# A change to a kernel

A Trainium2 kernel in raw Bass. Each change is traced through the code before it is run; then its result is given, and at the end why.

## The inputs

From the reference program:

~~~python
kernel_name = 'mk_seq_preln_d1_jaxref_r8_9670b2'
~~~

The reference program's inputs, by name, type and shape:

~~~text
L0_attn_x: float32 [16, 256, 128]
L0_attn_Wq: float32 [128, 128]
L0_attn_Wk: float32 [128, 128]
L0_attn_Wv: float32 [128, 128]
L0_attn_Wo: float32 [128, 128]
L0_ffn_Wqkv: float32 [6, 128, 3072]
L0_ffn_q_scale: float32 [6, 64]
L0_ffn_k_scale: float32 [6, 64]
L0_ffn_Wo: float32 [6, 1024, 128]
L0_ffn_ln_g: float32 [6, 128]
L0_ffn_ln_b: float32 [6, 128]
L0_ffn_W1: float32 [6, 128, 682]
L0_ffn_b1: float32 [6, 682]
L0_ffn_W2: float32 [6, 341, 128]
L0_ffn_b2: float32 [6, 128]
~~~

## The kernel

This version passes the check below. Parts that the changes do not touch are left out, as marked.

~~~python
from contextlib import ExitStack
import math
import concourse.bass as bass
from concourse import mybir
F32 = mybir.dt.float32
BF16 = mybir.dt.bfloat16
ALU = mybir.AluOpType
ACT = mybir.ActivationFunctionType
AX = mybir.AxisListType
P = 128
SEQS, SEQ, DIM = 16, 256, 128
TILES = SEQ // P
HA, DA = 16, 8
DEPTH, HEADS, DH = 6, 16, 64
INNER = HEADS * DH
# ... lines 16 to 27 left out
TABLE_SET = "natural_log_exp_and_others"
def need(eng, sem, value):
    if isinstance(value, int) and value <= 0:
        return
    eng.wait_ge(sem, value)
def need_apart(eng, idle, sem, value):
    need(eng, sem, value)
    eng.sem_inc(idle, 1)
def build(nc, x_in, wq_t, wk_t, wv_t, wo_t, wqkv, q_scale, k_scale, wo2, ln_g, ln_b, w1, b1, w2, b2,
          c_ident, c_winmask, c_causal, c_headmask, c_rot, out):
    with ExitStack() as ctx:
        def sb(name, shape, dt=F32):
            return ctx.enter_context(nc.sbuf_tensor(name, shape, dt))
# ... lines 41 to 43 left out
        xres = sb("xres", [P, SEQS * TILES, DIM])
        x1 = sb("x1", [P, SEQS * TILES, DIM])
# ... lines 46 to 53 left out
        Wqkv = sb("Wqkv", [P, 3 * INNER])
# ... lines 55 to 65 left out
        AQ = [area1[:, 2, :], sb("AQb", [P, 2048])[:, :]]
# ... lines 67 to 85 left out
        xn = sb("xn", [P, TILES, DIM])
        xnT = sb("xnT", [P, SEQ])
        G = sb("G", [P, NF, SEQ])
# ... lines 89 to 95 stand in the diff
        lw = sb("lw", [P, 6, TILES])
        statsb = sb("statsb", [P, TILES, 6])
# ... lines 98 to 112 left out
        V = [a.rearrange("p (t n) -> p t n", t=TILES) for a in (area2[:, 2048:4096], area5[:, :])]
# ... lines 114 to 117 left out
        names = ("d_x d_x2 d_wa d_wap d_rot d_c d_wq d_wk d_wv d_qks d_wo d_ln d_ff d_out i_const i_zero i_pad i_dve i_pool i_sp i_guess i_pe d_id d_wav d_hm "
                 "a_lnc a_lnr a_lnn a_xh a_xt a_xe a_qk a_qe a_ke a_km a_v a_ve a_s a_mx a_e a_t a_te "
                 "a_pv a_oe a_rc a_mu a_td i_slot a_on a_wo a_x1 b_lnc b_lnr b_lnn "
# ... lines 121 to 127 stand in the diff
         a_pv, a_oe, a_rc, a_mu, a_td, i_slot, a_on, a_wo, a_x1, b_lnc, b_lnr, b_lnn,
# ... lines 129 to 135 stand in the diff
        TR = [ps[:, 6, :], ps[:, 7, :]]
        N_CONST = 2
# ... lines 138 to 168 left out
            return (P0k[:, k, :, 0:P], P0k[:, k, :, P:SEQ], P1k[:, k, :, :])[int(b[1])]
        def block_seen(b):
# ... lines 171 to 185 stand in the diff
            return len(order) * n + order.index(x) + 1
        def upto(n):
            return min(n, UNITS - 1) if isinstance(n, int) else n
        def stack_steps(eng, step, lags):
# ... lines 190 to 201 left out
        def layer_of(u, lag, layer):
            return layer - 1 if isinstance(u, int) and u < lag else layer
        def place(h):
            return (h % 2) * PAIRS + h // 2
        def unit(u, back):
            if isinstance(u, int):
                k = (u - back) % SEQS * TILES
                return slice(k, k + TILES)
            return bass.ds((u - back) * TILES, TILES)
        @block.sync
        def _(sp):
# ... lines 213 to 266 left out
            def step(n, u, par, live, layer):
                now, one, two, three = live
                first = isinstance(u, int) and u == 0 and 0 < layer < DEPTH
# ... lines 270 to 292 left out
        def _(pool):
# ... lines 294 to 329 left out
            def make_sines(l):
# ... lines 331 to 333 left out
                for j in range(2):
                    sc = qks[:, j, :].unsqueeze(1).broadcast_to([P, TILES, DH])
                    pool.tensor_tensor(tab[:, :, j, 0:h], rot[:, :, 2 * j + 1, 0:h], sc[:, :, h:DH],
                                       ALU.mult).then_inc(s_tab, 1)
                    pool.tensor_tensor(tab[:, :, j, h:DH], rot[:, :, 2 * j + 1, h:DH], sc[:, :, 0:h],
                                       ALU.mult).then_inc(s_tab, 1)
                pool.wait_ge(s_tab, 6 * l + 6)
            def stage_x(n, u):
                need(pool, s_xt, n)
                need_apart(pool, i_pool, s_x, n + 1)
                pool.tensor_copy(xst[:, :, :], xres[:, unit(u, 0), :]).then_inc(s_st, 1)
            def keep_x2(n, u, last):
# ... lines 346 to 355 stand in the diff
                q4 = QH[:, col].rearrange("p (h d) -> p h d", d=DH)
# ... lines 357 to 363 stand in the diff
                T = 2 * n + t
                col = slice(j * INNER, (j + 1) * INNER)
# ... lines 366 to 378 stand in the diff
                p3 = Pr[:, t, :].rearrange("p (h k) -> p h k", h=HEADS)
                pool.tensor_tensor(p3, p3, lsum[:, 1, :].unsqueeze(2).broadcast_to([P, HEADS, 2 * WIN]),
                                   ALU.mult).then_inc(s_pn, 1)
            def step(n, u, par, live, layer):
                now, one, two, three = live
# ... lines 384 to 421 stand in the diff
                act.activation(w[:, 1, :], m[:, :, 1], ACT.Ln, bias=eps_c).then_inc(lsem, 1)
                need(act, lsem, 2 * n + 1)
                act.activation(w[:, 2, :], w[:, 1, :], ACT.Exp, bias=guess_c, scale=-0.5).then_inc(lsem, 1)
# ... lines 425 to 449 left out
            def a_step(n, par, head, mid, tail):
# ... lines 451 to 463 left out
                if mid:
                    need(act, a_t, NBLK * (n - 1))
                    if isinstance(n, int) and n == 1:
# ... lines 467 to 473 stand in the diff
                    a_evac(n - 1, "02")
# ... lines 475 to 490 left out
            def x_evac(n, par):
# ... lines 492 to 494 left out
                act.activation(xsT[h:DIM, par, 1:SEQ + 1], home("x")[h:DIM, 0:SEQ], ACT.Copy).then_inc(s_xe, 1)
            def exps(n, t):
                need(act, s_sub, 4 * n + 2 * t + 2)
                act.activation(Pr[:, t, :], Pr[:, t, :], ACT.Exp).then_inc(s_exp, 1)
            def gelus(n, c):
                m = FCH[c][1]
                need(act, s_h, 3 * n + c + 1)
                act.activation(G[0:m, c, :], home(f"h{c}")[0:m, SEQ:2 * SEQ], ACT.Gelu,
                               bias=b1s[0:m, 1, c:c + 1]).then_inc(s_gl, 1)
# ... lines 504 to 516 stand in the diff
            def squares(n, t, j):
                col = slice(j * INNER, (j + 1) * INNER)
                need(act, (s_hq, s_hk)[j], 4 * n + 2 * t + 2)
                act.activation(SQ[:, col], QH[:, col], ACT.Square).then_inc((s_sqq, s_sqk)[j], 1)
            def norm_guess(n, t):
                T = 2 * n + t
                need(act, s_fl, T + 1)
                act.activation(ss[:, 2, :], ss[:, 1, :], ACT.Ln).then_inc(s_lg, 1)
                need(act, s_lg, T + 1)
                act.activation(ss[:, 3 + t, :], ss[:, 2, :], ACT.Exp, bias=guess_c, scale=-0.5).then_inc(s_iv, 1)
            def v_evac(n, part, par):
                t, h = int(part[0]), int(part[1])
                need(act, s_pv, nth(n, PARTS["V"], part))
                act.activation(V[par][:, t, 512 * h:512 * h + 512], home("V" + part), ACT.Copy).then_inc(s_ve, 1)
            def turn_evac(n, x):
# ... lines 532 to 534 left out
                if x[0] == "k":
                    at = slice(WIN + P * t, WIN + P * t + P)
                    act.activation(kT[:, 4 * g:4 * g + 4, at], tr, ACT.Copy).then_inc(s_te, 1)
                else:
                    if x == "q10":
# ... lines 540 to 552 stand in the diff
                need(act, s_o, 2 * n + g + 1)
                c = 4 * g + 2 * b
                act.activation(oT[:, c:c + 2, :], ps[:, VALUE_HOME[g][b], :].rearrange("p (c n) -> p c n", c=2),
                               ACT.Copy).then_inc(s_oe, 1)
            def xn_evac(n, layer):
                need(act, s_xn, n + 1)
                act.wait_ge(d_ln, 32 * (layer + 1))
# ... lines 560 to 643 stand in the diff
            def moments(n, chain, src, st, m):
# ... lines 645 to 647 left out
                need_apart(dve, i_dve, chain, 2 * n + 1)
# ... lines 649 to 651 left out
            def newton(n, rsem, nsem, m, w):
                need(dve, rsem, 2 * n + 2)
                z, sq, y = w[:, 2, :], w[:, 3, :], w[:, 4, :]
                dve.tensor_tensor(sq, z, z, ALU.mult).then_inc(nsem, 1)
# ... lines 656 to 703 left out
            def a_step(n, par, head, mid, tail):
# ... lines 705 to 742 left out
                if isinstance(n, int) and n == 0:
                    dve.wait_ge(d_x2, 16)
            attention_steps(dve, a_step)
            a_gather(SEQS - 1)
# ... lines 747 to 758 stand in the diff
            def soft_sum(n, t):
                T = 2 * n + t
                need(dve, s_exp, T + 1)
                dve.tensor_reduce(lsum[:, 0, :], Pr[:, t, :].rearrange("p (h k) -> p h k", h=HEADS), AX.X, ALU.add).then_inc(s_sum, 1)
                need(dve, s_sum, T + 1)
                need(dve, s_pn, T)
                dve.reciprocal(lsum[:, 1, :], lsum[:, 0, :]).then_inc(s_rl, 1)
            def turn(n, t):
                T = 2 * n + t
                need(dve, s_pn, T + 1)
                dve.transpose(PTr[t][:, :, :, :].rearrange("p b h i -> p h b i"), Pr[:, t, :]).then_inc(s_T, 1)
            def gated(n, c):
                m = FCH[c][1]
                need(dve, s_gl, 3 * n + c + 1)
                dve.scalar_tensor_tensor(H[0:m, c, :], home(f"h{c}")[0:m, 0:SEQ], b1s[0:m, 0, c:c + 1],
                                         G[0:m, c, :], ALU.add, ALU.mult).then_inc(s_g, 1)
            def sum_q(n, t):
                T = 2 * n + t
                need(dve, s_sqq, T + 1)
                dve.tensor_reduce(ss[:, 0, 0:HEADS], SQ[:, 0:INNER].rearrange("p (h d) -> p h d", d=DH), AX.X, ALU.add).then_inc(s_rq, 1)
            def sum_k(n, t):
                T = 2 * n + t
                need(dve, s_sqk, T + 1)
                dve.tensor_reduce(ss[:, 0, HEADS:], SQ[:, INNER:].rearrange("p (h d) -> p h d", d=DH), AX.X, ALU.add).then_inc(s_rk, 1)
            def floor_norms(n, t):
                T = 2 * n + t
                need(dve, s_rq, T + 1)
                need(dve, s_rk, T + 1)
                dve.tensor_scalar(ss[:, 1, :], ss[:, 0, :], NORM_FLOOR * NORM_FLOOR, None, ALU.max, ALU.max,
                                  accum_out=junk[:, :]).then_inc(s_fl, 1)
                dve.tensor_scalar(small[:, t, 0, :], ss[:, 0, :], NORM_FLOOR * NORM_FLOOR, None, ALU.max).then_inc(s_nw, 1)
# ... lines 790 to 796 stand in the diff
                dve.wait_ge(s_nw, 4 * T + 2)
                dve.tensor_tensor(w, w, z, ALU.mult).then_inc(s_nw, 1)
                dve.wait_ge(s_nw, 4 * T + 3)
                dve.scalar_tensor_tensor(y, w, NEWTON, z, ALU.subtract, ALU.mult, reverse0=True).then_inc(s_nw, 1)
            def load_cosines(l):
                dve.wait_ge(s_tab, 6 * l + 2)
                dve.tensor_copy(cosp, ctab[:, :, :, :]).then_inc(s_ct, 1)
                dve.wait_ge(s_ct, l + 1)
# ... lines 805 to 829 stand in the diff
            def shifted(t):
                return x2s[:, t, 0:3:2, :]
            def x2_moments(n):
# ... lines 833 to 836 left out
                last.then_inc(s_lnc, 1)
# ... lines 838 to 852 left out
            def layer_norm(n):
                y = lnp[:, 1, :]
                dve.wait_ge(s_lnn, 4 * n + 4)
                for t in range(TILES):
                    last = dve.scalar_tensor_tensor(xn[:, t, :].rearrange("p (a e) -> p a e", a=2), shifted(t), mv[:, t, 0:1],
# ... lines 858 to 860 left out
            def step(n, u, par, live, layer):
                now, one, two, three = live
                begin = isinstance(n, int) and n == 0
                if now:
                    if isinstance(u, int) and u == 0:
                        load_cosines(layer)
                    if begin:
# ... lines 868 to 928 stand in the diff
            def a_turn(n, mid):
# ... lines 930 to 984 left out
            def a_output(n):
# ... lines 986 to 992 left out
            def a_step(n, par, head, mid, tail):
                old = 1 - par
# ... lines 995 to 1067 left out
                    a_scores(n, 6, par)
            pe.wait_ge(d_id, 16)
# ... lines 1070 to 1096 stand in the diff
                              W1[:, half * FF + f0:half * FF + f0 + m], xnT[:, :], start=True, stop=True)
                last.then_inc(s_h, 1)
            def project(n, kind, part, par):
                t, h = int(part[0]), int(part[1])
                at, done = (("Q", s_pq), ("K", s_pk), ("V", s_pv))[("Q", "K", "V").index(kind)]
                w0 = ("Q", "K", "V").index(kind) * INNER + 512 * h
                mm(home(kind + part), xsT[:, par, t * P:(t + 1) * P], Wqkv[:, w0:w0 + 512],
                   start=True, stop=True).then_inc(done, 1)
# ... lines 1105 to 1125 left out
            def turn(n, x):
                j, t, g = "qk".index(x[0]), int(x[1]), int(x[2])
                for c in range(4):
                    at = j * INNER + g * 512 + c * P
                    last = tp(home(x)[:, c * P:(c + 1) * P], AQ[t][:, at:at + P], ident[:, :])
# ... lines 1131 to 1138 stand in the diff
                        for k in range(2):
                            half = slice(DH * k, DH * k + DH)
                            last = mm(ps[32 * w:32 * w + 32, SCORE_HOME[k], 2 * WIN * c:2 * WIN * (c + 1)],
                                      qT[half, c, 32 * w:32 * w + 32], kT[half, c, k0:k0 + 2 * WIN],
                                      start=False, stop=True, skip_group_check=True)
# ... lines 1144 to 1150 stand in the diff
                        last = mm(home("y")[:, t * P:(t + 1) * P], H[0:k, c, t * P:(t + 1) * P], W2[0:k, c, :],
                                  start=(c == 0), stop=(c == NF - 1))
                last.then_inc(s_y, 1)
            def step(n, u, par, live, layer):
                now, one, two, three = live
                old = 1 - par
                static = isinstance(u, int)
                first = static and u == 0
                begin = isinstance(n, int) and n == 0
                loaded = 16 * (layer + 1)
                if begin:
                    pe.wait_ge(a_oe, SEQS)
# ... lines 1163 to 1278 stand in the diff
    f = np.float32
# ... lines 1280 to 1290 left out
    half = np.arange(0, DH, 2, dtype=f)
# ... lines 1292 to 1324 left out
~~~

## The check

Each version is built for the chip and then run in the instruction-level simulator with its race detector on. The run must end, and the outputs must be finite and agree with the reference within bounds. A version can fail by a data race, a semaphore race, a deadlock, NaN or inf, wrong values, a read of memory that it has not written, or a refusal by the build. The simulator fills memory that was never written with NaN and refuses most reads of bytes that still belong to an earlier tile.

## Change 1, to the kernel above

~~~diff
--- before.py
+++ after.py
@@ -89,7 +89,6 @@
         H = sb("H", [P, NF, SEQ])
         ss = sb("ss", [P, 5, 2 * HEADS])
         mx = sb("mx", [P, HEADS])
-        inv0 = sb("inv0", [P, 2 * HEADS])
         lsum = sb("lsum", [P, 2, HEADS])
         stats = sb("stats", [P, TILES, 6])
         mv = sb("mv", [P, TILES, 2])
@@ -121,7 +120,7 @@
                  "s_x s_st s_xt s_xe s_pq s_pk s_pv s_sqq s_sqk s_rq s_rk s_fl s_lg s_iv s_nw s_hq s_hk "
                  "s_aq s_ak s_bq s_bk s_rot s_tr s_te s_mk s_sc s_mx s_sub s_exp s_sum s_rl s_pn s_T "
                  "s_o s_oe s_ve s_wo s_r1 d_sh s_lnc s_lnr s_lnn s_ln s_xn s_xne s_h s_gl s_g s_y s_xc "
-                 "s_tab s_ct s_nq s_nk s_n0 s_half d_bd0 d_bd1")
+                 "s_tab s_ct s_nq s_nk s_n0 s_half d_wv1 d_bd0 d_bd1")
         S = {n: sem(n) for n in names.split()}
         (d_x, d_x2, d_wa, d_wap, d_rot, d_c, d_wq, d_wk, d_wv, d_qks, d_wo, d_ln, d_ff, d_out, i_const, i_zero, i_pad, i_dve, i_pool, i_sp, i_guess, i_pe, d_id, d_wav, d_hm,
          a_lnc, a_lnr, a_lnn, a_xh, a_xt, a_xe, a_qk, a_qe, a_ke, a_km, a_v, a_ve, a_s, a_mx, a_e, a_t, a_te,
@@ -129,7 +128,7 @@
          s_x, s_st, s_xt, s_xe, s_pq, s_pk, s_pv, s_sqq, s_sqk, s_rq, s_rk, s_fl, s_lg, s_iv, s_nw, s_hq, s_hk,
          s_aq, s_ak, s_bq, s_bk, s_rot, s_tr, s_te, s_mk, s_sc, s_mx, s_sub, s_exp, s_sum, s_rl, s_pn, s_T,
          s_o, s_oe, s_ve, s_wo, s_r1, d_sh, s_lnc, s_lnr, s_lnn, s_ln, s_xn, s_xne, s_h, s_gl, s_g, s_y, s_xc,
-         s_tab, s_ct, s_nq, s_nk, s_n0, s_half, d_bd0, d_bd1) = [S[n] for n in names.split()]
+         s_tab, s_ct, s_nq, s_nk, s_n0, s_half, d_wv1, d_bd0, d_bd1) = [S[n] for n in names.split()]
         cosp = ps[:, 2, 0:SEQ].rearrange("p (t j d) -> p t j d", t=TILES, j=2)
         small = ps[:, 2, SEQ:SEQ + 192].rearrange("p (t a h) -> p t a h", t=TILES, a=3)
         lnp = ps[:, 2, 448:452].rearrange("p (a t) -> p a t", t=TILES)
@@ -171,15 +170,17 @@
             return TURN[b].rearrange("p (h q) -> p h q", h=4)
         UNITS = DEPTH * SEQS
         STATIC = 4
-        HOME = {"x": 1, "xn": 1, "h0": 4, "h1": 0, "h2": 7, "y": 4, "out": 7,
-                "Q00": 0, "Q01": 1, "Q10": 0, "Q11": 4, "K00": 6, "K01": 5, "K10": 0, "K11": 7,
-                "V00": 4, "V01": 3, "V10": 1, "V11": 7,
-                "q00": 5, "q01": 4, "q10": 4, "q11": 4, "k00": 1, "k01": 4, "k10": 0, "k11": 5}
-        SCORE_HOME = (6, 3)
-        VALUE_HOME = ((3, 7), (5, 0))
-        PARTS = {"Q": ("01", "00", "10", "11"), "K": ("01", "00", "11", "10"), "V": ("10", "00", "11", "01")}
-        TURNS = ("q00", "q01", "k00", "k01", "q10", "q11", "k10", "k11")
-        EVICTED = ("q01", "q00", "k00", "k01", "q10", "k10", "k11", "q11")
+        HOME = {"x": 1, "xn": 7, "h0": 7, "h1": 0, "h2": 3, "y": 3, "out": 6,
+                "Q00": 0, "Q01": 1, "Q10": 7, "Q11": 4, "K00": 3, "K01": 0, "K10": 6, "K11": 4,
+                "V00": 5, "V01": 0, "V10": 7, "V11": 6,
+                "q00": 6, "q01": 6, "q10": 6, "q11": 6, "k00": 0, "k01": 7, "k10": 1, "k11": 1}
+        SCORE_HOME = (5, 4)
+        VALUE_HOME = ((7, 0), (7, 1))
+        PARTS = {"Q": ("00", "01", "10", "11"), "K": ("00", "01", "11", "10"), "V": ("00", "10", "11", "01")}
+        TURNS = ("k01", "q01", "k00", "q00", "k10", "q10", "k11", "q11")
+        EVICTED = ("k01", "q01", "k00", "q00", "q10", "k10", "k11", "q11")
+        MASKED = ("01", "00", "10", "11")
+        SUBTRACTED = ("01", "00", "11", "10")
         def home(x):
             return ps[:, HOME[x], :]
         def nth(n, order, x):
@@ -346,10 +347,10 @@
                 need_apart(pool, i_pool, s_r1, n + 1)
                 x2 = x2s[:, :, 0:2, :].rearrange("p t a e -> p t (a e)")
                 if last:
-                    whole = x1[:, unit(u, 2), :]
+                    whole = x1[:, unit(u, 3), :]
                     pool.tensor_tensor(whole, whole, x2, ALU.add).then_inc(s_xc, 1)
                 else:
-                    pool.tensor_copy(xres[:, unit(u, 2), :], x2).then_inc(s_xc, 1)
+                    pool.tensor_copy(xres[:, unit(u, 3), :], x2).then_inc(s_xc, 1)
             def sines(n, t, j):
                 col = slice(j * INNER, (j + 1) * INNER)
                 h = DH // 2
@@ -357,7 +358,7 @@
                 b4 = BQ[:, col].rearrange("p (h d) -> p h d", d=DH)
                 s4 = tab[:, t, j, :].unsqueeze(1).broadcast_to([P, HEADS, DH])
                 need(pool, (s_hq, s_hk)[j], 4 * n + 2 * t + 2)
-                need(pool, s_rot, 4 * n + 1 + j if t else 4 * n - 1 + j)
+                need(pool, s_rot, 4 * n + 1 + j if t else 4 * n - j)
                 for here, there in ((slice(0, h), slice(h, DH)), (slice(h, DH), slice(0, h))):
                     pool.tensor_tensor(b4[:, :, here], q4[:, :, there], s4[:, :, here], ALU.mult).then_inc((s_bq, s_bk)[j], 1)
             def rotated(n, t, j):
@@ -366,13 +367,6 @@
                 need(pool, (s_bq, s_bk)[j], 2 * T + 2)
                 need(pool, (s_aq, s_ak)[j], T + 1)
                 pool.tensor_tensor(AQ[t][:, col], AQ[t][:, col], BQ[:, col], ALU.add).then_inc(s_rot, 1)
-            def over_norms(n, j):
-                a3 = AQ[0][:, j * INNER:(j + 1) * INNER].rearrange("p (h d) -> p h d", d=DH)
-                if j == 0:
-                    need(pool, s_nw, 8 * n + 4)
-                need(pool, s_rot, 4 * n + 1 + j)
-                pool.tensor_tensor(a3, a3, inv0[:, j * HEADS:(j + 1) * HEADS].unsqueeze(2).broadcast_to([P, HEADS, DH]),
-                                   ALU.mult).then_inc(s_n0, 1)
             def normalise(n, t):
                 T = 2 * n + t
                 need(pool, s_rl, T + 1)
@@ -384,38 +378,38 @@
                 if now:
                     stage_x(n, u)
                 if one:
-                    rotated(n - 1, 0, 1)
-                if two:
-                    normalise(n - 2, 0)
-                if one:
                     sines(n - 1, 1, 1)
-                    over_norms(n - 1, 0)
                 if two:
                     normalise(n - 2, 1)
                 if one:
-                    sines(n - 1, 1, 0)
-                    over_norms(n - 1, 1)
+                    rotated(n - 1, 1, 1)
                     rotated(n - 1, 1, 0)
-                    rotated(n - 1, 1, 1)
+                if three:
+                    keep_x2(n - 3, u, layer_of(u, 3, layer) == DEPTH - 1)
                 if now:
                     if isinstance(u, int) and u == 0:
                         if n == 0:
                             make_cosines(0)
                         make_sines(layer)
+                    sines(n, 0, 0)
                     sines(n, 0, 1)
-                    sines(n, 0, 0)
                     rotated(n, 0, 0)
-                if two:
-                    keep_x2(n - 2, u, layer_of(u, 2, layer) == DEPTH - 1)
+                    rotated(n, 0, 1)
+                    sines(n, 1, 0)
+                if one:
+                    normalise(n - 1, 0)
                 if isinstance(u, int) and u == SEQS - 1 and layer < DEPTH - 1:
                     make_cosines(layer + 1)
-            stack_steps(pool, step, 2)
+            stack_steps(pool, step, 3)
         @block.scalar
         def _(act):
             act.dma_start(Wa[:, 0, :], wq_t).then_inc(d_wa, 16)
             act.preload_act_table_set(TABLE_SET)
             def load_qkv(l, part, done):
                 col = slice(part * INNER, (part + 1) * INNER)
+                act.dma_start(Wqkv[:, col], wqkv[l][:, col]).then_inc(done, 16)
+            def load_v(l, half, done):
+                col = slice(2 * INNER + 512 * half, 2 * INNER + 512 * half + 512)
                 act.dma_start(Wqkv[:, col], wqkv[l][:, col]).then_inc(done, 16)
             def rsqrt_guess(n, ready, lsem, m, w):
                 need(act, ready, 2 * n + 2)
@@ -467,7 +461,8 @@
                         act.wait_ge(i_zero, 2)
                         load_qkv(0, 0, d_wq)
                         load_qkv(0, 1, d_wk)
-                        load_qkv(0, 2, d_wv)
+                        load_v(0, 0, d_wv)
+                        load_v(0, 1, d_wv1)
                     a_exp(n - 1, 5)
                     a_exp(n - 1, 6)
                     a_exp(n - 1, 7)
@@ -504,13 +499,15 @@
             def keep_raw(n, j, part):
                 kind, done, kept = (("Q", s_pq, s_hq), ("K", s_pk, s_hk))[j]
                 t, h = int(part[0]), int(part[1])
-                if t == 0 and h:
+                if t == 0 and h == 0:
                     need(act, (s_bq, s_bk)[j], 4 * n)
                     need(act, (s_aq, s_ak)[j], 2 * n)
-                    need(act, (s_sqq, s_sqk)[j], 2 * n)
-                if t and (h == j or isinstance(n, int)):
+                    if j == 0 or isinstance(n, int):
+                        need(act, (s_sqq, s_sqk)[j], 2 * n)
+                if t and h == j:
                     need(act, (s_bq, s_bk)[j], 4 * n + 2)
                     need(act, (s_aq, s_ak)[j], 2 * n + 1)
+                    need(act, (s_sqq, s_sqk)[j], 2 * n + 1)
                 need(act, done, nth(n, PARTS[kind], part))
                 at = j * INNER + 512 * h
                 act.activation(QH[:, at:at + 512], home(kind + part), ACT.Copy).then_inc(kept, 1)
@@ -540,13 +537,14 @@
                         need(act, s_sc, 2 * n + 1)
                     act.activation(qT[:, 4 * g:4 * g + 4, :], tr, ACT.Copy).then_inc(s_te, 1)
             def put_mask(n, t, g):
-                if t and g == 0:
-                    need(act, s_sub, 4 * n + 1)
-                if t == 0:
-                    if g:
-                        need(act, s_oe, 4 * n - 3)
-                    else:
-                        need(act, s_hk, nth(upto(n + 1), PARTS["K"], "00"))
+                if t == 0 and g:
+                    need(act, s_sub, nth(n - 1, SUBTRACTED, "11"))
+                elif t == 0:
+                    need(act, s_ve, nth(n, PARTS["V"], "00"))
+                elif g == 0:
+                    need(act, s_sub, nth(n, SUBTRACTED, "00"))
+                else:
+                    need(act, s_hk, nth(upto(n + 1), PARTS["K"], "11"))
                 act.activation(ps[:, SCORE_HOME[g], :].rearrange("p (h k) -> p h k", k=2 * WIN),
                                wmask_f[:, t, :].unsqueeze(1).broadcast_to([P, HEADS // 2, 2 * WIN]), ACT.Copy).then_inc(s_mk, 1)
             def o_evac(n, g, b):
@@ -560,84 +558,93 @@
                 act.activation(xnT[:, :], home("xn")[:, 0:SEQ], ACT.Identity, bias=lnb[:, :], scale=lng[:, :]).then_inc(s_xne, 1)
             def step(n, u, par, live, layer):
                 now, one, two, three = live
-                swap = isinstance(u, int) and 0 < layer < DEPTH
+                more = isinstance(u, int) and u == SEQS - 1 and layer < DEPTH - 1
+                swap = isinstance(u, int) and u == 0 and 0 < layer < DEPTH
                 if now:
                     x_evac(n, par)
-                if two:
-                    exps(n - 2, 1)
-                if one:
-                    v_evac(n - 1, "11", 1 - par)
-                    keep_raw(n - 1, 0, "10")
-                    keep_raw(n - 1, 0, "11")
-                    if swap and u == 0:
-                        load_qkv(layer, 0, d_wq)
+                if one:
+                    v_evac(n - 1, "00", 1 - par)
+                    v_evac(n - 1, "10", 1 - par)
+                    if swap:
+                        load_v(layer, 0, d_wv)
+                    put_mask(n - 1, 0, 0)
+                if now:
+                    keep_raw(n, 0, "00")
+                if one:
+                    turn_evac(n - 1, "q00")
+                if three:
+                    rsqrt_guess(n - 3, s_lnc, s_lnr, mv, lw)
+                if now:
+                    keep_raw(n, 0, "01")
+                if one:
+                    norm_guess(n - 1, 1)
+                if now:
+                    keep_raw(n, 1, "00")
+                    squares(n, 0, 0)
                 if three:
                     xn_evac(n - 3, layer_of(u, 3, layer))
-                    act.preload_act_table_set("gelu_and_others")
-                if one:
-                    v_evac(n - 1, "01", 1 - par)
-                    if swap and u == 0:
-                        load_qkv(layer, 2, d_wv)
-                if three:
-                    gelus(n - 3, 0)
-                if now:
-                    keep_raw(n, 1, "01")
-                if three:
-                    gelus(n - 3, 1)
-                if now:
-                    keep_raw(n, 1, "00")
-                if three:
-                    gelus(n - 3, 2)
-                if one:
-                    squares(n - 1, 1, 0)
-                    turn_evac(n - 1, "q01")
-                if three:
-                    act.preload_act_table_set(TABLE_SET)
                 if now:
                     if isinstance(n, int) and n == 0:
                         rsqrt_guess(SEQS - 1, b_lnc, b_lnr, mvb, lwb)
-                    keep_raw(n, 0, "01")
-                    keep_raw(n, 0, "00")
-                if one:
-                    put_mask(n - 1, 0, 0)
-                    turn_evac(n - 1, "q00")
-                    norm_guess(n - 1, 1)
-                    turn_evac(n - 1, "k00")
+                    keep_raw(n, 1, "01")
+                if three:
+                    act.preload_act_table_set("gelu_and_others")
+                    gelus(n - 3, 0)
+                if one:
+                    v_evac(n - 1, "11", 1 - par)
+                if now:
+                    squares(n, 0, 1)
+                if three:
+                    gelus(n - 3, 1)
+                if one:
+                    turn_evac(n - 1, "q10")
+                    turn_evac(n - 1, "k10")
+                if now:
+                    keep_raw(n, 0, "10")
+                if three:
+                    gelus(n - 3, 2)
+                if now:
+                    keep_raw(n, 0, "11")
+                    if more:
+                        load_qkv(layer + 1, 0, d_wq)
+                if three:
+                    act.preload_act_table_set(TABLE_SET)
+                if one:
+                    exps(n - 1, 0)
+                    turn_evac(n - 1, "k11")
                 if two:
                     o_evac(n - 2, 0, 0)
                 if one:
-                    turn_evac(n - 1, "k01")
-                    put_mask(n - 1, 0, 1)
-                if now:
-                    squares(n, 0, 1)
+                    turn_evac(n - 1, "q11")
+                if now:
+                    keep_raw(n, 1, "11")
+                if one:
+                    put_mask(n - 1, 1, 0)
+                    put_mask(n - 1, 1, 1)
+                if now:
+                    norm_guess(n, 0)
+                    keep_raw(n, 1, "10")
+                    if more:
+                        load_qkv(layer + 1, 1, d_wk)
                 if two:
                     o_evac(n - 2, 0, 1)
                     o_evac(n - 2, 1, 0)
-                if now:
-                    squares(n, 0, 0)
-                if two:
                     o_evac(n - 2, 1, 1)
                 if now:
-                    v_evac(n, "10", par)
-                if one:
-                    turn_evac(n - 1, "q10")
-                    put_mask(n - 1, 1, 0)
-                    exps(n - 1, 0)
-                    put_mask(n - 1, 1, 1)
-                    turn_evac(n - 1, "k10")
-                    turn_evac(n - 1, "k11")
-                    turn_evac(n - 1, "q11")
-                if now:
-                    norm_guess(n, 0)
-                    keep_raw(n, 1, "11")
-                    keep_raw(n, 1, "10")
-                    if isinstance(u, int) and u == SEQS - 1 and layer < DEPTH - 1:
-                        load_qkv(layer + 1, 1, d_wk)
                     squares(n, 1, 1)
-                if two:
-                    rsqrt_guess(n - 2, s_lnc, s_lnr, mv, lw)
-                if now:
-                    v_evac(n, "00", par)
+                    squares(n, 1, 0)
+                if one:
+                    exps(n - 1, 1)
+                if now:
+                    put_mask(n, 0, 1)
+                if one:
+                    v_evac(n - 1, "01", 1 - par)
+                    if swap:
+                        load_v(layer, 1, d_wv1)
+                if now:
+                    turn_evac(n, "k01")
+                    turn_evac(n, "q01")
+                    turn_evac(n, "k00")
             stack_steps(act, step, 3)
         @block.vector
         def _(dve):
@@ -747,12 +754,12 @@
             a_divide(SEQS - 1)
             s3 = [ps[:, b, :].rearrange("p (h k) -> p h k", k=2 * WIN) for b in SCORE_HOME]
             def row_max(n, t, g):
-                if g == 0:
-                    need(dve, s_sc, 2 * n + t + 1)
+                need(dve, s_sc, 2 * n + t + 1)
                 dve.tensor_reduce(mx[:, 8 * g:8 * g + 8], s3[g], AX.X, ALU.max).then_inc(s_mx, 1)
             def less_max(n, t, g):
-                T = 2 * n + t
-                need(dve, s_mx, 2 * T + g + 1)
+                need(dve, s_mx, nth(n, SUBTRACTED, f"{t}{g}"))
+                if t == 0 and g:
+                    need(dve, s_T, 2 * n - 1)
                 dve.tensor_tensor(Pr[:, t, 512 * g:512 * g + 512].rearrange("p (h k) -> p h k", k=2 * WIN), s3[g],
                                   mx[:, 8 * g:8 * g + 8].unsqueeze(2).broadcast_to([P, HEADS // 2, 2 * WIN]),
                                   ALU.subtract).then_inc(s_sub, 1)
@@ -790,7 +797,7 @@
             def inverse_norms(n, t):
                 T = 2 * n + t
                 v, w, z = small[:, t, 0, :], small[:, t, 1, :], ss[:, 3 + t, :]
-                y = small[:, t, 2, :] if t else inv0[:, :]
+                y = small[:, t, 2, :]
                 need(dve, s_nw, 4 * T + 1)
                 need(dve, s_iv, T + 1)
                 dve.tensor_tensor(w, v, z, ALU.mult).then_inc(s_nw, 1)
@@ -805,25 +812,26 @@
             def cosines(n, t, j):
                 col = slice(j * INNER, (j + 1) * INNER)
                 need(dve, (s_hq, s_hk)[j], 4 * n + 2 * t + 2)
-                if t == 0 and j == 0:
-                    need(dve, s_tr, nth(n - 1, TURNS, "q00"))
+                if t and j == 0:
+                    need(dve, s_tr, nth(n - 1, TURNS, "q11"))
                 dve.tensor_tensor(AQ[t][:, col].rearrange("p (h d) -> p h d", d=DH),
                                   QH[:, col].rearrange("p (h d) -> p h d", d=DH),
                                   cosp[:, t, j, :].unsqueeze(1).broadcast_to([P, HEADS, DH]),
                                   ALU.mult).then_inc((s_aq, s_ak)[j], 1)
-            def over_norms(n, j):
-                a3 = AQ[1][:, j * INNER:(j + 1) * INNER].rearrange("p (h d) -> p h d", d=DH)
-                need(dve, s_nw, 8 * n + 8)
-                need(dve, s_rot, 4 * n + 3 + j)
-                dve.tensor_tensor(a3, a3, small[:, 1, 2, j * HEADS:(j + 1) * HEADS].unsqueeze(2).broadcast_to([P, HEADS, DH]),
-                                  ALU.mult).then_inc((s_nq, s_nk)[j], 1)
+            def over_norms(n, t, j):
+                a3 = AQ[t][:, j * INNER:(j + 1) * INNER].rearrange("p (h d) -> p h d", d=DH)
+                need(dve, s_nw, 8 * n + 4 * t + 4)
+                need(dve, s_rot, 4 * n + (4 - j if t else 1 + j))
+                dve.tensor_tensor(a3, a3, small[:, t, 2, j * HEADS:(j + 1) * HEADS].unsqueeze(2).broadcast_to([P, HEADS, DH]),
+                                  ALU.mult).then_inc((s_nq, s_nk)[j] if t else s_n0, 1)
             def residual2(n, u, last):
                 need(dve, s_y, n + 1)
                 need(dve, s_xc, n + 1)
-                xr = (x1 if last else xres)[:, unit(u, 2), :]
+                xr = (x1 if last else xres)[:, unit(u, 3), :]
                 dve.tensor_tensor(xr, home("y")[:, 0:SEQ].rearrange("p (t e) -> p t e", t=TILES), xr, ALU.add).then_inc(s_x, 1)
             def residual1(n, u):
                 need(dve, s_wo, n + 1)
+                need(dve, s_xc, n)
                 dve.tensor_tensor(x2s[:, :, 0:2, :].rearrange("p t a e -> p t (a e)"),
                                   home("out")[:, 0:SEQ].rearrange("p (t e) -> p t e", t=TILES),
                                   xres[:, unit(u, 2), :], ALU.add).then_inc(s_r1, 1)
@@ -868,61 +876,64 @@
                         a_residual(SEQS - 1)
                     cosines(n, 0, 0)
                 if one:
-                    inverse_norms(n - 1, 1)
-                    over_norms(n - 1, 0)
-                    over_norms(n - 1, 1)
+                    over_norms(n - 1, 1, 0)
+                    row_max(n - 1, 0, 1)
+                if three:
+                    gated(n - 3, 0)
+                if one:
+                    less_max(n - 1, 0, 1)
+                    row_max(n - 1, 0, 0)
+                if three:
+                    gated(n - 3, 1)
+                if now:
+                    cosines(n, 0, 1)
+                if one:
+                    less_max(n - 1, 0, 0)
+                if three:
+                    gated(n - 3, 2)
                 if now:
                     sum_k(n, 0)
                     if begin:
                         x1_norm(SEQS - 1)
-                if one:
-                    row_max(n - 1, 0, 0)
-                    row_max(n - 1, 0, 1)
-                    less_max(n - 1, 0, 0)
-                    less_max(n - 1, 0, 1)
-                if now:
                     sum_q(n, 0)
+                    cosines(n, 1, 0)
+                    floor_norms(n, 0)
+                if one:
+                    soft_sum(n - 1, 0)
+                if now:
+                    inverse_norms(n, 0)
+                    cosines(n, 1, 1)
+                if one:
+                    row_max(n - 1, 1, 1)
+                    row_max(n - 1, 1, 0)
+                    less_max(n - 1, 1, 1)
+                    less_max(n - 1, 1, 0)
+                if now:
+                    sum_q(n, 1)
                 if two:
                     residual1(n - 2, u)
                 if now:
-                    cosines(n, 0, 1)
-                    floor_norms(n, 0)
-                if one:
-                    soft_sum(n - 1, 0)
+                    sum_k(n, 1)
+                if one:
+                    soft_sum(n - 1, 1)
+                    turn(n - 1, 0)
+                if now:
+                    floor_norms(n, 1)
+                if three:
+                    residual2(n - 3, u, layer_of(u, 3, layer) == DEPTH - 1)
                 if two:
                     x2_moments(n - 2)
                 if one:
-                    row_max(n - 1, 1, 0)
-                    row_max(n - 1, 1, 1)
-                    less_max(n - 1, 1, 0)
-                    less_max(n - 1, 1, 1)
+                    turn(n - 1, 1)
                 if two:
                     ln_roots(n - 2)
                     layer_norm(n - 2)
                 if now:
-                    inverse_norms(n, 0)
-                if one:
-                    soft_sum(n - 1, 1)
-                if now:
-                    cosines(n, 1, 1)
-                if one:
-                    turn(n - 1, 0)
-                if two:
-                    gated(n - 2, 0)
-                if one:
-                    turn(n - 1, 1)
-                if two:
-                    gated(n - 2, 1)
-                    gated(n - 2, 2)
-                if now:
-                    cosines(n, 1, 0)
-                    sum_k(n, 1)
-                    sum_q(n, 1)
-                if two:
-                    residual2(n - 2, u, layer_of(u, 2, layer) == DEPTH - 1)
-                if now:
-                    floor_norms(n, 1)
-            stack_steps(dve, step, 2)
+                    over_norms(n, 0, 1)
+                    over_norms(n, 0, 0)
+                    inverse_norms(n, 1)
+                    over_norms(n, 1, 1)
+            stack_steps(dve, step, 3)
         @block.tensor
         def _(pe):
             mm, tp = pe.matmul, pe.transpose
@@ -1070,27 +1081,26 @@
             attention_steps(pe, a_step)
             def turn_x(n):
                 need(pe, s_st, n + 1)
-                need(pe, s_ve, nth(n - 1, PARTS["V"], "10"))
                 for t in range(TILES):
                     last = tp(home("x")[:, t * P:(t + 1) * P], xst[:, t, :], ident[:, :])
                 last.then_inc(s_xt, 1)
             def turn_xn(n):
                 need(pe, s_ln, n + 1)
-                if isinstance(n, int):
-                    need(pe, s_ve, nth(upto(n + 2), PARTS["V"], "10"))
+                need(pe, s_ve, nth(upto(n + 2), PARTS["V"], "10"))
                 for t in range(TILES):
                     last = tp(home("xn")[:, t * P:(t + 1) * P], xn[:, t, :], ident[:, :])
                 last.then_inc(s_xn, 1)
             def hidden(n, c):
                 if c == 0:
                     need(pe, s_xne, n + 1)
-                    need(pe, s_hq, nth(upto(n + 2), PARTS["Q"], "11"))
+                elif c == 1:
+                    need(pe, s_hk, nth(upto(n + 3), PARTS["K"], "01"))
+                    if isinstance(n, int):
+                        need(pe, s_ve, nth(upto(n + 1), PARTS["V"], "01"))
+                else:
+                    need(pe, s_hk, nth(upto(n + 3), PARTS["K"], "00"))
                     if isinstance(n, int):
                         need(pe, s_x, SEQS + n)
-                elif c == 1:
-                    need(pe, s_hq, nth(upto(n + 2), PARTS["Q"], "10"))
-                else:
-                    need(pe, s_ve, nth(upto(n + 2), PARTS["V"], "11"))
                 f0, m = FCH[c]
                 for half in range(2):
                     last = mm(home(f"h{c}")[0:m, half * SEQ:(half + 1) * SEQ],
@@ -1131,8 +1141,8 @@
                 last.then_inc(s_tr, 1)
             def scores(n, t):
                 need_apart(pe, i_pe, s_mk, 4 * n + 2 * t + 2)
-                need_apart(pe, i_pe, s_te, max(nth(n, EVICTED, x) for x in ("k01", "q00")) if isinstance(n, int) and t == 0
-                           else nth(n, EVICTED, "q11" if t else "k01"))
+                if isinstance(n, int):
+                    need_apart(pe, i_pe, s_te, nth(n, EVICTED, "q11" if t else "q00"))
                 for c in range(PAIRS):
                     for w in range(NWIN):
                         k0 = P * t + WIN * w
@@ -1144,7 +1154,6 @@
                 last.then_inc(s_sc, 1)
             def feed_out(n):
                 need(pe, s_g, 3 * n + 3)
-                need(pe, s_te, nth(upto(n + 2), EVICTED, "q01"))
                 for t in range(TILES):
                     for c, (_, m) in enumerate(FCH):
                         k = m + (c == NF - 1)
@@ -1163,116 +1172,119 @@
                 if now:
                     turn_x(n)
                 if one:
-                    need(pe, s_hk, nth(n - 1, PARTS["K"], "10"))
-                    project(n - 1, "Q", "10", old)
-                    need(pe, s_hk, nth(n - 1, PARTS["K"], "11"))
-                    project(n - 1, "V", "11", old)
-                    need(pe, s_ve, nth(n - 1, PARTS["V"], "00"))
-                    project(n - 1, "Q", "11", old)
-                if now:
+                    if static and u == 1:
+                        pe.wait_ge(d_wv, loaded)
+                    project(n - 1, "V", "00", old)
+                    if static and u == 1:
+                        pe.wait_ge(d_wv1, loaded)
+                    need(pe, s_te, nth(n - 1, EVICTED, "k01"))
+                    project(n - 1, "V", "10", old)
+                if now:
+                    if first:
+                        pe.wait_ge(d_wq, loaded)
+                    need(pe, s_te, nth(n - 1, EVICTED, "k00"))
+                    need(pe, s_xe, n + 1)
+                    project(n, "Q", "00", par)
+                if one:
+                    need(pe, s_te, nth(n - 1, EVICTED, "q01"))
+                    turn(n - 1, "q00")
+                if now:
+                    project(n, "Q", "01", par)
+                    if begin:
+                        a_output(SEQS - 1)
                     if first:
                         pe.wait_ge(d_wk, loaded)
-                    need(pe, s_xe, n + 1)
+                    need(pe, s_x, SEQS + n - 3)
+                    project(n, "K", "00", par)
+                if one:
+                    need(pe, s_te, nth(n - 1, EVICTED, "q00"))
+                    project(n - 1, "V", "11", old)
+                if now:
+                    need(pe, s_hq, nth(n, PARTS["Q"], "00"))
                     project(n, "K", "01", par)
                 if three:
                     turn_xn(n - 3)
                 if one:
-                    need(pe, s_sub, 4 * (n - 2) + 4)
-                    project(n - 1, "V", "01", old)
-                if now:
-                    need(pe, s_sub, 4 * (n - 2) + 3)
-                    project(n, "K", "00", par)
-                    if begin:
-                        a_output(SEQS - 1)
+                    scores(n - 1, 0)
                 if three:
                     if static and u == 3:
                         pe.wait_ge(d_ff, 16 * N_FF * (layer + 1))
                     hidden(n - 3, 0)
+                if one:
+                    need(pe, s_nk, n)
+                    if static:
+                        need(pe, s_hq, nth(upto(n), PARTS["Q"], "01"))
+                    turn(n - 1, "k10")
+                if three:
                     hidden(n - 3, 1)
                     hidden(n - 3, 2)
                 if one:
-                    need(pe, s_n0, 2 * (n - 1) + 1)
-                    need(pe, s_hk, nth(upto(n), PARTS["K"], "01"))
-                    turn(n - 1, "q00")
+                    need(pe, s_nq, n)
+                    need(pe, s_ve, nth(n - 1, PARTS["V"], "11"))
+                    turn(n - 1, "q10")
+                if now:
                     need(pe, s_g, 3 * (n - 3) + 1)
                     if static:
-                        need(pe, s_hq, nth(n - 1, PARTS["Q"], "11"))
-                    turn(n - 1, "q01")
-                if now:
-                    if first:
-                        pe.wait_ge(d_wq, loaded)
-                    project(n, "Q", "01", par)
-                    need(pe, s_g, 3 * (n - 3) + 2)
-                    if static:
-                        need(pe, s_hq, nth(n - 1, PARTS["Q"], "10"))
-                    project(n, "Q", "00", par)
-                if three:
-                    feed_out(n - 3)
+                        need(pe, s_ve, nth(n - 1, PARTS["V"], "10"))
+                    if begin:
+                        pe.wait_ge(a_x1, SEQS)
+                    project(n, "Q", "10", par)
+                    need(pe, s_sub, nth(n - 1, SUBTRACTED, "01"))
+                    project(n, "Q", "11", par)
+                if one:
+                    need(pe, s_te, nth(n - 1, EVICTED, "k10"))
+                    turn(n - 1, "k11")
                 if two:
                     need_apart(pe, i_pe, d_bd0, 16 * N_BAND[0] * (n - 1))
                     need_apart(pe, i_pe, d_bd1, 16 * N_BAND[1] * (n - 1))
-                    need_apart(pe, i_pe, s_ve, nth(upto(n - 1), PARTS["V"], "01"))
+                    need_apart(pe, i_pe, s_hq, nth(upto(n), PARTS["Q"], "10"))
+                    need_apart(pe, i_pe, s_g, 3 * (n - 3) + 2)
                     values(n - 2, 0, 0, par)
-                if one:
-                    need(pe, s_n0, 2 * (n - 1) + 2)
-                    need(pe, s_hq, nth(upto(n), PARTS["Q"], "01"))
-                    turn(n - 1, "k00")
+                if now:
+                    need(pe, s_hq, nth(n, PARTS["Q"], "11"))
+                    project(n, "K", "11", par)
+                if one:
+                    need(pe, s_te, nth(n - 1, EVICTED, "q10"))
+                    turn(n - 1, "q11")
                 if two:
                     need_apart(pe, i_pe, s_half, 2 * (n - 2) + 1)
                     values(n - 2, 0, 1, par)
-                if one:
-                    need(pe, s_x, SEQS + n - 2)
-                    if static:
-                        need(pe, s_te, nth(n - 1, EVICTED, "q01"))
-                    turn(n - 1, "k01")
+                if three:
+                    feed_out(n - 3)
                 if two:
-                    need_apart(pe, i_pe, s_te, nth(upto(n - 1), EVICTED, "q00"))
-                    need_apart(pe, i_pe, s_hq, nth(upto(n), PARTS["Q"], "00"))
+                    need_apart(pe, i_pe, s_te, nth(upto(n - 1), EVICTED, "k11"))
+                    need_apart(pe, i_pe, s_oe, 4 * (n - 2) + 1)
                     values(n - 2, 1, 0, par)
                 if now:
-                    if first:
-                        pe.wait_ge(d_wv, loaded)
-                    need(pe, s_te, nth(n - 1, EVICTED, "k00"))
-                    if begin:
-                        need(pe, s_hq, 1)
-                    project(n, "V", "10", par)
+                    need(pe, s_te, nth(n - 1, EVICTED, "q11"))
+                    project(n, "K", "10", par)
                 if two:
                     need_apart(pe, i_pe, s_half, 2 * (n - 2) + 2)
                     values(n - 2, 1, 1, par)
                 if one:
-                    scores(n - 1, 0)
-                    need(pe, s_nq, n)
-                    turn(n - 1, "q10")
+                    scores(n - 1, 1)
                 if two:
                     if static and u == 2:
                         pe.wait_ge(d_wo, 16 * (layer + 1))
                     need(pe, s_oe, 4 * (n - 2) + 2)
+                    need(pe, s_hk, nth(upto(n), PARTS["K"], "10"))
                     output(n - 2, 0, 0)
                     output(n - 2, 1, 0)
                     need(pe, s_oe, 4 * (n - 2) + 4)
                     output(n - 2, 0, 1)
                     output(n - 2, 1, 1)
                 if one:
-                    need(pe, s_te, nth(n - 1, EVICTED, "q10"))
-                    turn(n - 1, "q11")
-                    need(pe, s_nk, n)
-                    turn(n - 1, "k10")
-                    turn(n - 1, "k11")
-                if now:
+                    project(n - 1, "V", "01", old)
+                if now:
+                    need(pe, s_n0, 2 * n + 1)
+                    turn(n, "k01")
+                    need(pe, s_n0, 2 * n + 2)
                     need(pe, s_r1, n - 1)
-                    if begin:
-                        pe.wait_ge(a_x1, SEQS)
                     if static:
-                        need(pe, s_ve, nth(n - 1, PARTS["V"], "11"))
-                    project(n, "K", "11", par)
-                    need(pe, s_te, nth(n - 1, EVICTED, "k10"))
-                    if begin:
-                        need(pe, s_hq, 2)
-                    project(n, "K", "10", par)
-                if one:
-                    scores(n - 1, 1)
-                if now:
-                    project(n, "V", "00", par)
+                        need(pe, s_hk, nth(n, PARTS["K"], "10"))
+                    turn(n, "q01")
+                    need(pe, s_ve, nth(n - 1, PARTS["V"], "01"))
+                    turn(n, "k00")
             stack_steps(pe, step, 3)
 def constants():
     import numpy as np
~~~

### Trace

1. Hunks in diff order.
   - `inv0` (SBUF) is dropped; semaphore `d_wv1` is added to both name lists.
   - `HOME`, `SCORE_HOME`, `VALUE_HOME`, `PARTS`, `TURNS`, `EVICTED` move PSUM banks and evacuation orders. `MASKED` and `SUBTRACTED` are new.
   - Pool: `keep_x2` goes from lag 2 to 3, `over_norms` leaves, `sines` gets a new `s_rot` count, the step is reordered, lags 3.
   - ACT: `load_v` halves; new waits in `keep_raw` and `put_mask`; the step is reordered; `rsqrt_guess` goes from `n - 2` under `two` to `n - 3` under `three`.
   - DVE: new waits in `row_max`, `less_max`, `cosines`, `residual1`; `over_norms` covers both t; the step is reordered, lags 3.
   - PE: new waits in `turn_xn` and `hidden`, the `s_te` wait of `scores` kept only where n is an int; the step is reordered.

2. Do the order tuples match the issue orders? ACT keeps Q 00,01,10,11 and K 00,01,11,10. V is evacuated 00,10,11,01. PE turns k01,q01,k00 in step n, then q00,k10,q10,k11,q11 in step n+1, as `TURNS` says. ACT evicts k01,q01,k00,q00,q10,k10,k11,q11, as `EVICTED` says. `less_max` runs 01,00,11,10, as `SUBTRACTED` says. All agree.

3. Rotation counts. Pool now issues `rotated` as (0,0),(0,1),(1,1),(1,0), giving `s_rot` 4n+1 to 4n+4. `over_norms` needs `4 * n + (4 - j if t else 1 + j)`: 1, 2 for t=0; 3 for K and 4 for Q at t=1. `sines` at t=0 needs `4 * n - j`, the prior unit's consumer of the same BQ half. These are right.

4. Are the new operands legal? `over_norms` on DVE reads AQ (SBUF) and `small` (bank 2), one PSUM tensor input, which the Trainium skill's PSUM page permits. `inverse_norms` writes `y` as fp32 into `small`. No printed Pool line reads `small`, so GpSimd gains no PSUM operand.

5. Bank 4: Q11(n) waits `s_sub` for "01" of n-1, K11(n) waits `s_hq` for Q11, and mask (n-1,1,1) waits `s_hk` for K11(n). Mask (n,0,1) waits `s_sub` "11" of n-1. The chain is complete. Q11 and K11 cover all 512 columns with `start=True`, so the accumulate bits are set for the score matmuls.

6. Bank 5: V00(n-1) has no `s_sub` wait of its own. Can it overwrite scores of (n-2,1) still being read? PE has already waited `s_n0` at 2(n-1)+1 for `turn(n - 1, "k01")`; that increment comes from a DVE instruction behind `less_max(n-2,1,0)` in the strict FIFO queue. It is ordered.

7. Bank 7: V10(n-1) waits for k01 evicted, xn(n-3) waits `s_ve` V10(n-1), and h0 waits `s_xne`. Q10(n) waits `s_g` 3(n-3)+1. Values (n-2,0,0) wait `s_hq` Q10(n). No gap is seen. Bank 3: K00(n) waits `s_x` at SEQS+n-3, which is `residual2(n-4)`.

8. Buffers without an explicit wait. `squares` overwrites SQ: `norm_guess(n-1,1)` (s_fl 2n) precedes `squares(n,0,*)` and `norm_guess(n,0)` precedes `squares(n,1,*)`, so both sums have finished. In a dynamic step `scores(n-1,0)` drops its `s_te` wait, but PE waited for q00(n-1) before V11(n-1). For t=1 the wait for q11 before K10(n) serves.

9. Weights. `load_v(layer, 0, ...)` follows the evacuation of V10 of the last unit, `load_v(layer, 1, ...)` that of V01. PE waits `d_wv` and `d_wv1` at u == 1. Q and K loads follow Q11 and K10 at u == 15. The halves are not overwritten early.

10. Cross-engine order of the layer-norm chain. DVE step n issues, near its end:
   `x2_moments(n - 2)`, `turn(n - 1, 1)`, `ln_roots(n - 2)`, `layer_norm(n - 2)`, then `over_norms(n, 0, 1)`.
   The guess that feeds the root of unit n-2 is now issued on ACT by `rsqrt_guess(n - 3, s_lnc, s_lnr, mv, lw)`, which for that unit falls in ACT step n+1. In the old code it was `rsqrt_guess(n - 2, ...)`, in ACT step n.

11. Does anything in ACT's queue before that guess need DVE work behind `ln_roots`? ACT step n ends with `turn_evac(n, "k01")`, `"q01"`, `"k00"`. Those evacuate PE's `turn(n, "k01")`, which stands behind `need(pe, s_n0, 2 * n + 1)`. `s_n0` at 2n+1 is `over_norms(n, 0, 1)`, from `(s_nq, s_nk)[j] if t else s_n0`. It sits on DVE after `ln_roots(n - 2)` and `layer_norm(n - 2)`.

12. Smallest trip, n = 2. Units 0 and 1 have no LN work on DVE before this step. DVE step 2 reaches `ln_roots(0)`. `rsqrt_guess(0)` is in ACT step 3, behind ACT step 2's `turn_evac(2, "k01")` and step 3's `x_evac(3)`, V evacuations, mask, Q00 and `turn_evac(2, "q00")`. `turn_evac(2, "k01")` needs `s_tr` from PE, PE needs `s_n0` >= 5, and `s_n0` stands at 4 until DVE runs `over_norms(2, 0, 1)`, after `ln_roots(0)` and `layer_norm(0)`. The circle is DVE `ln_roots(0)` → ACT `rsqrt_guess(0)` → ACT `turn_evac(2,"k01")` → PE `turn(2,"k01")` → DVE `over_norms(2,0,1)` → DVE `ln_roots(0)`. ScalarE and VectorE queues are strict FIFO, so neither can step over its head.

13. Does `ln_roots` really wait for `s_lnr`? Its body is left out. What is printed: `layer_norm` waits `s_lnn` 4n+4 and reads `lnp[:, 1, :]`; the sibling `newton` starts with `need(dve, rsem, 2 * n + 2)` and takes `z` from `w[:, 2, :]`, exactly what `rsqrt_guess` writes. `rsqrt_guess` with `s_lnr` and `lw` has no other printed consumer. The remaining escape is a root computed wholly on DVE, which would leave the guess without use.

14. Is the similar late pairing at the end of the DVE step also stuck? `inverse_norms(n, 1)` waits `s_iv` from `norm_guess(n, 1)` in ACT step n+1. What ACT needs before it (k01, q01, k00, q00 turns) follows `over_norms(n, 0, *)`, which DVE issues before `inverse_norms(n, 1)`. Apart from the guess of step 12, that pairing would resolve. It shows the contrast: `ln_roots` stands on the wrong side of `over_norms(n, 0, *)`.

15. Weighing: banks, counts and weight reloads hold on the printed lines. The wait circle of step 12 involves queue order only, so it is met on every schedule, at the third unit of the first layer. The forecast is a deadlock; the one doubt is the unseen body of `ln_roots`.

Verdict before the run: it deadlocks (chance of passing: 13 in 100).

### Result

The version deadlocked.

~~~text
DeadlockException: Deadlock detected!
simulate(): machine quiescent with 26 timeline(s) still parked — deadlock:
  core 0 I-11254: parked on SemWait { wait: SyncWait { sync_type: semaphore, id: 194, ant_name: Some("s_lnr"), wait_mode: sem_ge_imm, wait_value: Some(2), wait_reg: None }, receive_overhead_ns: 7 }
  core 0 I-123: parked on SemWait { wait: SyncWait { sync_type: semaphore, id: 191, ant_name: Some("s_r1"), wait_mode: sem_ge_imm, wait_value: Some(2), wait_reg: None }, receive_overhead_ns: 0 }
  core 0 I-1648: parked on SemWait { wait: SyncWait { sync_type: semaphore, id: 169, ant_name: Some("s_hq"), wait_mode: sem_ge_imm, wait_value: Some(14), wait_reg: None }, receive_overhead_ns: 8 }
  core 0 I-19019: parked on SemWait { wait: SyncWait { sync_type: semaphore, id: 208, ant_name: Some("s_n0"), wait_mode: sem_ge_imm, wait_value: Some(5), wait_reg: None }, receive_overhead_ns: 29 }
[cut]
~~~

## Trying a fix

Step 12 found it: `s_lnr` at 2 is VectorE's wait for unit 0's guess, and `s_n0` at 5 is PE's wait before `turn(2, "k01")`. Likely `ln_roots` holds the first. ScalarE must issue `rsqrt_guess(n - 2)` before `turn_evac(n, "k01")`, leaving VectorE's order intact.

~~~diff
--- before.py
+++ after.py
@@ -573,6 +573,4 @@
                 if one:
                     turn_evac(n - 1, "q00")
-                if three:
-                    rsqrt_guess(n - 3, s_lnc, s_lnr, mv, lw)
                 if now:
                     keep_raw(n, 0, "01")
@@ -642,4 +640,6 @@
                     if swap:
                         load_v(layer, 1, d_wv1)
+                if two:
+                    rsqrt_guess(n - 2, s_lnc, s_lnr, mv, lw)
                 if now:
                     turn_evac(n, "k01")
~~~

The guess now precedes the evacuation that closed the circle. `x2_moments(n - 2)` needs only earlier ScalarE work, such as `exps(n - 1, 1)`, `squares(n, 1, 0)` and the `o_evac` calls. Counts, buffers and the active table set stay the same, and the drain steps keep `two`. The main risk is a second fault from step 3 onward, where `three` first runs, or at a layer boundary, which the early stop hid. A pass is likely. Chance of passing: 76 in 100.

The patched version passed the check.

The pass confirms that moving the guess ahead of the three evacuations opens the circle; the patched version was not run on a chip. It cures the fault. That `ln_roots` holds the wait remains a guess at left-out lines. Only the guess's move to `n - 3` is taken back. The `"k01"`, `"q01"` and `"k00"` evacuations came after `x2_moments(n - 2)` in any case: `turn(n, "k01")` waits for `over_norms(n, 0, 1)`, which VectorE issues behind it.

## Why change 1 failed

The deciding rule is in-order issue on each engine: the Trainium skill's PSUM page calls the ScalarE and VectorE queues strict FIFO. Before the change `rsqrt_guess(n - 2, ...)` stood in ACT's own step n, and ACT evacuated unit n's t = 0 turns only in step n + 1, so no turn evacuated ahead of that guess waited for DVE work behind the same unit's root. The same waits would hang a chip (not run).

The trace in hindsight. The forecast was right, and by the real cause. Steps 10 to 12 decided it, and they hold. Step 13 rested on the unseen body of `ln_roots`; the message shows that the wait on `s_lnr` exists, though not which line holds it. Step 14's claim that `inverse_norms(n, 1)` would resolve once the circle is gone agrees with the patched version, which leaves that pairing as it was and passes. The trace named no second fault, and the run showed none.

To carry over. When a producer moves later on an in-order engine, or other work moves ahead of it, list everything queued ahead of it there, and check that none of it needs, directly or through another engine, work the consumer's engine issues after the consumer's wait.
